# Second pair of PSUM banks for the attention spread, and a new division and order of the context and output stages over the engines

A Trainium2 kernel in raw Bass, reviewed for correctness before it was run.

## The reference

~~~python
import numpy as np
import jax
import jax.numpy as jnp
def _softmax(x, axis=-1):
    return jax.nn.softmax(x, axis=axis)
def _gelu(x):
    return jax.nn.gelu(x, approximate=True)
def _silu(x):
    return jax.nn.silu(x)
def _sigmoid(x):
    return jax.nn.sigmoid(x)
def _layernorm(x, axis=-1, eps=1e-05):
    m = jnp.mean(x, axis=axis, keepdims=True)
    v = jnp.var(x, axis=axis, keepdims=True)
    return (x - m) / jnp.sqrt(v + eps)
def _scatter_add(tgt, idx, src, axis=0):
    return tgt.at[idx].add(src)
def _segment_sum(src, seg, n):
    return jax.ops.segment_sum(src, seg, n)
kernel_name = 'mk_cond_resid_d1_seqx_r4_9310d2'
def setup_inputs(seed: int=0):
    np.random.seed(seed)
    _w = jnp.asarray
    def _rec_inputs():
        import jax
        import jax.numpy as jnp
        _rk = jax.random.key(seed)
        x = -5.722e-05 + 0.9998 * jax.random.normal(jax.random.fold_in(_rk, 1), (8, 256, 256), jnp.float32)
        _lenS = 256 - jax.random.randint(jax.random.fold_in(_rk, 7), (8,), 0, max(1, 256 // 4) + 1, jnp.int32)
        _lenS2 = 256 - jax.random.randint(jax.random.fold_in(_rk, 8), (8,), 0, max(1, 256 // 4) + 1, jnp.int32)
        cond_1024 = -0.0142567 + 1.00875 * jax.random.normal(jax.random.fold_in(_rk, 11), (8, 256), jnp.float32)
        return (x, cond_1024)
    x, cond_1024 = _rec_inputs()
    def _L0_cond_setup():
        import jax, jax.numpy as jnp
        import numpy as np
        MODEL_DIM = 256
        NUM_HEADS = 16
        HEAD_DIM = MODEL_DIM // NUM_HEADS
        BATCH = 16
        KEY_LEN = 1024
        key = jax.random.key(seed)
        ks = jax.random.split(key, 10)
        u = lambda k, shape: jax.random.uniform(k, shape, jnp.float32, -0.5, 0.5)
        return {'hidden_states': jax.random.normal(ks[0], (BATCH, 1, MODEL_DIM), jnp.float32), 'key_value_states': jax.random.normal(ks[1], (BATCH, KEY_LEN, MODEL_DIM), jnp.float32), 'Wq': u(ks[2], (MODEL_DIM, MODEL_DIM)), 'bq': u(ks[3], (MODEL_DIM,)), 'Wk': u(ks[4], (MODEL_DIM, MODEL_DIM)), 'bk': u(ks[5], (MODEL_DIM,)), 'Wv': u(ks[6], (MODEL_DIM, MODEL_DIM)), 'bv': u(ks[7], (MODEL_DIM,)), 'Wo': u(ks[8], (MODEL_DIM, MODEL_DIM)), 'bo': u(ks[9], (MODEL_DIM,))}
    _L0_cond_all = _L0_cond_setup()
    _L0_cond_in = {k: v for k, v in _L0_cond_all.items() if k in ('Wq', 'bq', 'Wk', 'bk', 'Wv', 'bv', 'Wo', 'bo')}
    del _L0_cond_all
    return {'x': x, 'cond_1024': cond_1024, 'L0_cond_Wq': _L0_cond_in['Wq'], 'L0_cond_bq': _L0_cond_in['bq'], 'L0_cond_Wk': _L0_cond_in['Wk'], 'L0_cond_bk': _L0_cond_in['bk'], 'L0_cond_Wv': _L0_cond_in['Wv'], 'L0_cond_bv': _L0_cond_in['bv'], 'L0_cond_Wo': _L0_cond_in['Wo'], 'L0_cond_bo': _L0_cond_in['bo']}
def reference(x, cond_1024, L0_cond_Wq, L0_cond_bq, L0_cond_Wk, L0_cond_bk, L0_cond_Wv, L0_cond_bv, L0_cond_Wo, L0_cond_bo):
    import jax
    import jax.numpy as jnp
    def _L0_cond_ref(hidden_states, key_value_states, Wq, bq, Wk, bk, Wv, bv, Wo, bo):
        import jax, jax.numpy as jnp
        import numpy as np
        MODEL_DIM = 256
        NUM_HEADS = 16
        HEAD_DIM = MODEL_DIM // NUM_HEADS
        BATCH = 16
        KEY_LEN = 1024
        B, K = (key_value_states.shape[0], key_value_states.shape[1])
        H, Dh = (NUM_HEADS, HEAD_DIM)
        q = hidden_states @ Wq.T + bq
        k = key_value_states @ Wk.T + bk
        v = key_value_states @ Wv.T + bv
        q = q.reshape(B, 1, H, Dh).transpose(0, 2, 1, 3)
        k = k.reshape(B, K, H, Dh).transpose(0, 2, 1, 3)
        v = v.reshape(B, K, H, Dh).transpose(0, 2, 1, 3)
        q = q / jnp.sqrt(jnp.asarray(Dh, q.dtype))
        scores = jnp.einsum('bhqd,bhkd->bhqk', q, k)[:, :, 0, :]
        attn = jnp.clip(scores, 0.0, 1.0)
        context = attn[..., None] * v
        context = context.transpose(0, 2, 1, 3).reshape(B, K, H * Dh)
        output = context @ Wo.T + bo
        return output
    x = x + _L0_cond_ref(cond_1024[:, None, :], x, L0_cond_Wq, L0_cond_bq, L0_cond_Wk, L0_cond_bk, L0_cond_Wv, L0_cond_bv, L0_cond_Wo, L0_cond_bo)
    return x
_drawn_inputs = setup_inputs
def setup_inputs(seed=0):
    import zlib
    import numpy as np
    out = dict(_drawn_inputs(seed))
    spreads = {}
    factors = {'L0_cond_bo': 2.819}
    for name, (base, spread) in spreads.items():
        noise = np.random.default_rng([zlib.crc32(name.encode()), seed]).standard_normal(out[name].shape)
        drawn = base * np.exp(spread * noise) if base else spread * noise
        out[name] = jnp.asarray(drawn.astype(out[name].dtype))
    for name, factor in factors.items():
        out[name] = (out[name] * factor).astype(out[name].dtype)
    return out
~~~

## The kernel before

This version passed the check below.

~~~python
from contextlib import ExitStack
import concourse.bass as bass
from concourse import mybir
F32 = mybir.dt.float32
F32R = mybir.dt.float32r
BF16 = mybir.dt.bfloat16
ALU = mybir.AluOpType
ACT = mybir.ActivationFunctionType
P = 128
B, T, D = 8, 256, 256
HEADS, HEAD = 16, 16
K = D // P
N = 512
CHUNKS = B * T // N
BPC = N // T
PAIRS = CHUNKS // 2
HPK = HEADS // K
Q = 32
SLOT = 160
WARM = 9
BQ, BK, BV, BO = 0, K, 2 * K, 3 * K
ONE_HOT = 4 * K
IN_HEAD = ONE_HOT + 2 * HEADS
SMALL = IN_HEAD + HPK
def build(nc, x_t, wq_cond, wk, wv, wo, small, y_t):
    with ExitStack() as ctx:
        def sb(name, shape, dt=F32):
            return ctx.enter_context(nc.sbuf_tensor(name, shape, dt))
        def bank(name):
            return ctx.enter_context(nc.psum_tensor(name, [P, N], F32))
        def sem(name):
            return ctx.enter_context(nc.semaphore(name))
        x_s = sb("x_s", [P, CHUNKS, K, N])
        x_h = sb("x_h", [P, CHUNKS, K, N], F32R)
        x_l = sb("x_l", [P, CHUNKS, K, N], F32R)
        v_s = sb("v_s", [P, CHUNKS, K, N])
        ctx_s = sb("ctx_s", [P, CHUNKS, K, N])
        ctx_h = sb("ctx_h", [P, CHUNKS, K, N], F32R)
        ctx_l = sb("ctx_l", [P, CHUNKS, K, N], F32R)
        y_s = sb("y_s", [P, CHUNKS, K, N])
        wqc_s = sb("wqc_s", [P, K, D + B])
        wk_s = sb("wk_s", [P, K, D])
        wv_s = sb("wv_s", [P, K, D])
        wv_h = sb("wv_h", [P, K, D], F32R)
        wv_l = sb("wv_l", [P, K, D], F32R)
        wo_s = sb("wo_s", [P, K, D])
        wo_h = sb("wo_h", [P, K, D], F32R)
        wo_l = sb("wo_l", [P, K, D], F32R)
        small_s = sb("small_s", [P, SMALL])
        q_s = sb("q_s", [P, K, B])
        q_heads = sb("q_heads", [P, K, B, HPK])
        bk_heads = sb("bk_heads", [P, K, P])
        a_st = sb("a_st", [P, K, B, SLOT], F32R)
        a_flat = a_st[:].rearrange("p k b s -> p k (b s)")
        score_bias = sb("score_bias", [P, PAIRS, BPC])
        low_s = sb("low_s", [P, N])
        sum_s = sb("sum_s", [P, N])
        clip_s = sb("clip_s", [P, N])
        attn = sb("attn", [P, PAIRS, N], F32R)
        spread = sb("spread", [P, 2, K, P], F32R)
        zeros = sb("zeros", [P, N], BF16)
        act_warm = sb("act_warm", [P, 1])
        acc = [[bank(f"acc{c}_{m}") for m in range(K)] for c in range(2)]
        e_ps = [bank(f"e_ps{k}") for k in range(K)]
        s_ps = bank("s_ps")
        p_ps = bank("p_ps")
        q_ps = p_ps[:, 0:K * B].rearrange("p (k b) -> p k b", k=K)
        cb_ps = p_ps[:, 16:16 + B].rearrange("p (r c b) -> p r c b", r=PAIRS, c=2)
        a_ps = p_ps[:, 256:512].rearrange("p (k b h) -> p k b h", k=K, b=B)
        x_in = [[sem(f"x_in{c}_{k}") for k in range(K)] for c in range(CHUNKS)]
        wv_in = [sem(f"wv_in{k}") for k in range(K)]
        wqc_in, wk_in, wo_in, small_in = (sem(s) for s in ("wqc_in", "wk_in", "wo_in", "small_in"))
        zeros_set = sem("zeros_set")
        a_zeroed = sem("a_zeroed")
        bk_zeroed = sem("bk_zeroed")
        bk_set = sem("bk_set")
        wv_high, wv_low, wo_high, wo_low = (sem(s) for s in ("wv_high", "wv_low", "wo_high", "wo_low"))
        xh_done = sem("xh_done")
        xl_done = sem("xl_done")
        xl_pool = sem("xl_pool")
        q_made, q_biased, q_spread = (sem(s) for s in ("q_made", "q_biased", "q_spread"))
        a_made, a_high, a_low = (sem(s) for s in ("a_made", "a_high", "a_low"))
        cb_set = sem("cb_set")
        spread_set = sem("spread_set")
        v_made, v_kept = sem("v_made"), sem("v_kept")
        s_made, s_low, s_sum, s_clip = (sem(s) for s in ("s_made", "s_low", "s_sum", "s_clip"))
        attn_high, attn_low = sem("attn_high"), sem("attn_low")
        e_made = sem("e_made")
        ctx_made, ctx_high, ctx_low = (sem(s) for s in ("ctx_made", "ctx_high", "ctx_low"))
        o_made, o_kept = sem("o_made"), sem("o_kept")
        y_dve, y_pool, y_out = sem("y_dve"), sem("y_pool"), sem("y_out")
        DVE_XL = 2
        LAST = CHUNKS - 1
        HALF = N // 2
        def bias(at, k):
            return small_s[:, at + k:at + k + 1]
        block = ctx.enter_context(nc.Block())
        @block.sync
        def _(sp):
            for k in range(K):
                sp.dma_start(wv_s[:, k, :], wv[:, k, :]).then_inc(wv_in[k], 16)
                sp.dma_start(x_s[:, 0, k, :], x_t[0, :, k, :]).then_inc(x_in[0][k], 16)
            sp.dma_start(wqc_s[:], wq_cond).then_inc(wqc_in, 16)
            sp.dma_start(small_s[:], small).then_inc(small_in, 16)
            for k in range(K):
                sp.dma_start(x_s[:, 1, k, :], x_t[1, :, k, :]).then_inc(x_in[1][k], 16)
            sp.dma_start(wk_s[:], wk).then_inc(wk_in, 16)
            for c in range(2, CHUNKS):
                for k in range(K):
                    sp.dma_start(x_s[:, c, k, :], x_t[c, :, k, :]).then_inc(x_in[c][k], 16)
            sp.dma_start(wo_s[:], wo).then_inc(wo_in, 16)
            for c in range(LAST):
                sp.wait_ge(y_dve, c + 1)
                sp.dma_start(y_t[c, 0], y_s[:, c, 0, :]).then_inc(y_out, 16)
                sp.wait_ge(y_pool, c + 1)
                sp.dma_start(y_t[c, 1], y_s[:, c, 1, :]).then_inc(y_out, 16)
            sp.wait_ge(y_dve, LAST + 1)
            sp.dma_start(y_t[LAST, 0], y_s[:, LAST, 0, :]).then_inc(y_out, 16)
            for h in range(2):
                cols = slice(h * HALF, (h + 1) * HALF)
                sp.wait_ge(y_dve, LAST + 2 + h)
                sp.dma_start(y_t[LAST, 1, :, cols], y_s[:, LAST, 1, cols]).then_inc(y_out, 16)
            sp.wait_ge(y_out, 16 * (2 * CHUNKS + 1))
        @block.gpsimd
        def _(pool):
            pool.memset(a_st[:].bitcast(F32), 0.0).then_inc(a_zeroed, 1)
            pool.memset(bk_heads[:], 0.0).then_inc(bk_zeroed, 1)
            pool.wait_ge(bk_zeroed, 1)
            pool.wait_ge(small_in, 16)
            for k in range(K):
                for par in range(2):
                    at = 2 * Q + par * Q + k * HPK
                    pool.tensor_scalar(bk_heads[:, k, at:at + HPK], small_s[:, IN_HEAD:IN_HEAD + HPK],
                                       bias(BK, k), float(HEAD) ** -0.5, ALU.mult, ALU.mult).then_inc(bk_set, 1)
            for c in range(DVE_XL, CHUNKS):
                for k in range(K):
                    pool.wait_ge(xh_done, K * c + k + 1)
                    pool.tensor_tensor(x_l[:, c, k, :], x_s[:, c, k, :], x_h[:, c, k, :].bitcast(F32),
                                       ALU.subtract).then_inc(xl_pool, 1)
            for c in range(LAST):
                pool.wait_ge(o_kept, c + 1)
                pool.tensor_tensor(y_s[:, c, 1, :], y_s[:, c, 1, :], x_s[:, c, 1, :], ALU.add).then_inc(y_pool, 1)
        @block.scalar
        def _(act):
            def x_high(c, k):
                act.wait_ge(x_in[c][k], 16)
                act.copy(x_h[:, c, k, :], x_s[:, c, k, :]).then_inc(xh_done, 1)
            def keep_v(c):
                for m in range(K):
                    act.wait_ge(v_made, K * c + m + 1)
                    act.activation(v_s[:, c, m, :], acc[c % 2][m][:], ACT.Identity, bias=bias(BV, m)
                                   ).then_inc(v_kept, 1)
            def score_low(r):
                act.wait_ge(s_made, r + 1)
                if r == 0:
                    act.wait_ge(cb_set, 2)
                else:
                    act.wait_ge(s_sum, r)
                for j in range(BPC):
                    act.activation(low_s[2 * Q:, j * T:(j + 1) * T], s_ps[2 * Q:, j * T:(j + 1) * T], ACT.Identity,
                                   bias=score_bias[2 * Q:, r, j:j + 1]).then_inc(s_low, 1)
            def ctx_round(c):
                for k in range(K):
                    act.wait_ge(ctx_made, K * c + k + 1)
                    act.copy(ctx_h[:, c, k, :], ctx_s[:, c, k, :]).then_inc(ctx_high, 1)
            def keep_output(c):
                act.wait_ge(o_made, K * c + 2)
                act.activation(y_s[:, c, 1, :], acc[c % 2][1][:], ACT.Identity, bias=bias(BO, 1)).then_inc(o_kept, 1)
            act.wait_ge(zeros_set, 1)
            act.activation(act_warm[:], zeros[:, 0:1], ACT.Identity)
            for k in range(K):
                act.wait_ge(wv_in[k], 16)
                act.copy(wv_h[:, k, :], wv_s[:, k, :]).then_inc(wv_high, 1)
                x_high(0, k)
            for k in range(K):
                x_high(1, k)
            act.wait_ge(small_in, 16)
            keep_v(0)
            for k in range(K):
                x_high(2, k)
            keep_v(1)
            for k in range(K):
                x_high(3, k)
            act.wait_ge(wo_in, 16)
            act.copy(wo_h[:], wo_s[:]).then_inc(wo_high, 1)
            score_low(0)
            keep_v(2)
            score_low(1)
            ctx_round(0)
            keep_v(3)
            ctx_round(1)
            for c in range(2, CHUNKS):
                keep_output(c - 2)
                ctx_round(c)
            keep_output(LAST - 1)
        @block.vector
        def _(dve):
            def x_low(c, k):
                dve.wait_ge(xh_done, K * c + k + 1)
                dve.tensor_tensor(x_l[:, c, k, :], x_s[:, c, k, :], x_h[:, c, k, :].bitcast(F32),
                                  ALU.subtract).then_inc(xl_done, 1)
            def attention(r):
                half = slice(0, 2 * Q)
                dve.wait_ge(s_low, BPC * (r + 1))
                dve.tensor_tensor(sum_s[half], s_ps[half], low_s[2 * Q:], ALU.add).then_inc(s_sum, 1)
                dve.wait_ge(s_sum, r + 1)
                dve.tensor_scalar(clip_s[half], sum_s[half], 0.0, 1.0, ALU.max, ALU.min).then_inc(s_clip, 1)
                dve.wait_ge(s_clip, r + 1)
                dve.tensor_copy(attn[half, r, :], clip_s[half]).then_inc(attn_high, 1)
                dve.wait_ge(attn_high, r + 1)
                dve.tensor_tensor(attn[2 * Q:, r, :], clip_s[half], attn[half, r, :].bitcast(F32),
                                  ALU.subtract).then_inc(attn_low, 1)
            def context(c):
                for k in range(K):
                    dve.wait_ge(e_made, K * c + k + 1)
                    dve.wait_ge(v_kept, K * c + k + 1)
                    dve.tensor_tensor(ctx_s[:, c, k, :], e_ps[k][:], v_s[:, c, k, :], ALU.mult).then_inc(ctx_made, 1)
                for k in range(K):
                    dve.wait_ge(ctx_high, K * c + k + 1)
                    dve.tensor_tensor(ctx_l[:, c, k, :], ctx_s[:, c, k, :], ctx_h[:, c, k, :].bitcast(F32),
                                      ALU.subtract).then_inc(ctx_low, 1)
            def output(c, m, bank, cols=slice(0, N)):
                dve.scalar_tensor_tensor(y_s[:, c, m, cols], bank[:, cols], bias(BO, m), x_s[:, c, m, cols],
                                         ALU.add, ALU.add).then_inc(y_dve, 1)
            dve.memset(zeros[:], 0.0).then_inc(zeros_set, 1)
            for k in range(K):
                dve.wait_ge(wv_high, k + 1)
                dve.tensor_tensor(wv_l[:, k, :], wv_s[:, k, :], wv_h[:, k, :].bitcast(F32), ALU.subtract
                                  ).then_inc(wv_low, 1)
                x_low(0, k)
            dve.wait_ge(small_in, 16)
            dve.tensor_copy(spread[:].rearrange("p c k (h r) -> p (c k h) r", r=HEAD),
                            small_s[:, ONE_HOT:ONE_HOT + 2 * HEADS].unsqueeze(2).to_broadcast([P, 2 * HEADS, HEAD])
                            ).then_inc(spread_set, 1)
            x_low(1, 0)
            dve.wait_ge(q_made, 1)
            dve.tensor_tensor(q_s[:], q_ps, small_s[:, BQ:BQ + K].unsqueeze(2).to_broadcast([P, K, B]),
                              ALU.add).then_inc(q_biased, 1)
            dve.wait_ge(q_biased, 1)
            dve.scalar_tensor_tensor(
                q_heads[:].rearrange("p k b h -> p (k b) h"),
                q_s[:].rearrange("p k b -> p (k b)").unsqueeze(2).to_broadcast([P, K * B, HPK]), float(HEAD) ** -0.5,
                small_s[:, IN_HEAD:IN_HEAD + HPK].unsqueeze(1).to_broadcast([P, K * B, HPK]),
                ALU.mult, ALU.mult).then_inc(q_spread, 1)
            x_low(1, 1)
            dve.wait_ge(a_made, 1)
            dve.wait_ge(a_zeroed, 1)
            dve.tensor_copy(a_st[:, :, :, 0:HEADS], a_ps).then_inc(a_high, 1)
            dve.wait_ge(a_high, 1)
            dve.tensor_tensor(a_st[:, :, :, 2 * Q:2 * Q + HEADS], a_ps, a_st[:, :, :, 0:HEADS].bitcast(F32),
                              ALU.subtract).then_inc(a_low, 1)
            for par in range(2):
                rows = slice((2 + par) * Q, (3 + par) * Q)
                dve.tensor_copy(score_bias[rows], cb_ps[rows, :, par, :]).then_inc(cb_set, 1)
            attention(0)
            dve.wait_ge(wo_high, 1)
            dve.tensor_tensor(wo_l[:], wo_s[:], wo_h[:].bitcast(F32), ALU.subtract).then_inc(wo_low, 1)
            attention(1)
            context(0)
            context(1)
            for c in range(LAST - 1):
                dve.wait_ge(o_made, K * c + 1)
                output(c, 0, acc[c % 2][0])
                context(c + 2)
            dve.wait_ge(o_made, K * (LAST - 1) + 1)
            output(LAST - 1, 0, acc[(LAST - 1) % 2][0])
            dve.wait_ge(o_made, K * LAST + 1)
            output(LAST, 0, acc[LAST % 2][0])
            for h in range(2):
                dve.wait_ge(o_made, K * LAST + 2 + h)
                output(LAST, 1, e_ps[h], slice(h * HALF, (h + 1) * HALF))
        @block.tensor
        def _(pe):
            def xl_ready(c):
                if c < DVE_XL:
                    pe.wait_ge(xl_done, K * (c + 1))
                else:
                    pe.wait_ge(xl_pool, K * (c + 1 - DVE_XL))
            def value_high(c, k):
                if c == 0:
                    pe.wait_ge(wv_high, k + 1)
                pe.wait_ge(xh_done, K * c + k + 1)
                for m in range(K):
                    pe.matmul(acc[c % 2][m][:], wv_h[:, k, m * P:(m + 1) * P], x_h[:, c, k, :],
                              start=(k == 0), stop=False)
                for m in range(K):
                    if c == 0:
                        pe.wait_ge(wv_low, k + 1)
                    pe.matmul(acc[c % 2][m][:], wv_l[:, k, m * P:(m + 1) * P], x_h[:, c, k, :],
                              start=False, stop=False)
            def value_low(c):
                xl_ready(c)
                for m in range(K):
                    for k in range(K):
                        last = pe.matmul(acc[c % 2][m][:], wv_h[:, k, m * P:(m + 1) * P], x_l[:, c, k, :],
                                         start=False, stop=(k == K - 1))
                    last.then_inc(v_made, 1)
            def query():
                pe.wait_ge(wqc_in, 16)
                for m in range(K):
                    for k in range(K):
                        last = pe.matmul(q_ps[:, m, :], wqc_s[:, k, m * P:(m + 1) * P], wqc_s[:, k, D:D + B],
                                         start=(k == 0), stop=(k == K - 1))
                last.then_inc(q_made, 1)
            def score_weights():
                pe.wait_ge(q_spread, 1)
                pe.wait_ge(wk_in, 16)
                for k in range(K):
                    for j in range(K):
                        pe.matmul(a_ps[:, k, :, j * HPK:(j + 1) * HPK], wk_s[:, j, k * P:(k + 1) * P],
                                  q_heads[:, j], start=True, stop=True)
                pe.wait_ge(bk_set, 2 * K)
                for k in range(K):
                    last = pe.matmul(p_ps[:, 16:16 + B], bk_heads[:, k, :], q_s[:, k, :],
                                     start=(k == 0), stop=(k == K - 1))
                last.then_inc(a_made, 1)
            def scores(r):
                if r == 0:
                    pe.wait_ge(a_low, 1)
                else:
                    pe.wait_ge(s_sum, r)
                for j in range(BPC):
                    for par in range(2):
                        c = 2 * r + par
                        b = c * BPC + j
                        at = b * SLOT - par * Q
                        if j == 0:
                            pe.wait_ge(xh_done, K * (c + 1))
                            xl_ready(c)
                        for x in (x_h, x_l):
                            for k in range(K):
                                last = pe.matmul(s_ps[:, j * T:(j + 1) * T], a_flat[:, k, at:at + P],
                                                 x[:, c, k, j * T:(j + 1) * T],
                                                 start=(par == 0 and x is x_h and k == 0),
                                                 stop=(par == 1 and x is x_l and k == K - 1))
                last.then_inc(s_made, 1)
            def expand(c):
                r = c // 2
                pe.wait_ge(attn_low, r + 1)
                if c == 0:
                    pe.wait_ge(spread_set, 1)
                for k in range(K):
                    if c > 0:
                        pe.wait_ge(ctx_made, K * (c - 1) + k + 1)
                    pe.matmul(e_ps[k][:], spread[:, c % 2, k, :], attn[:, r, :], start=True, stop=True
                              ).then_inc(e_made, 1)
            def project(c):
                if c < 2:
                    pe.wait_ge(v_kept, K * (c + 3))
                else:
                    pe.wait_ge(y_dve, c - 1)
                    pe.wait_ge(o_kept, c - 1)
                for k in range(K):
                    pe.wait_ge(ctx_high, K * c + k + 1)
                    for m in range(K):
                        for n, w in enumerate((wo_h, wo_l)):
                            if c == 0 and k == 0 and m == 0:
                                pe.wait_ge((wo_high, wo_low)[n], 1)
                            pe.matmul(acc[c % 2][m][:], w[:, k, m * P:(m + 1) * P], ctx_h[:, c, k, :],
                                      start=(k == 0 and n == 0), stop=False)
                pe.wait_ge(ctx_low, K * (c + 1))
                for m in range(K):
                    for k in range(K):
                        last = pe.matmul(acc[c % 2][m][:], wo_h[:, k, m * P:(m + 1) * P], ctx_l[:, c, k, :],
                                         start=False, stop=(k == K - 1))
                    last.then_inc(o_made, 1)
            def project_last(m, bank, cols=slice(0, N)):
                c = LAST
                for n, (w, x) in enumerate(((wo_h, ctx_h), (wo_l, ctx_h), (wo_h, ctx_l))):
                    for k in range(K):
                        if m == 0 and n != 1:
                            pe.wait_ge(ctx_high if n == 0 else ctx_low, K * c + k + 1)
                        last = pe.matmul(bank[:, cols], w[:, k, m * P:(m + 1) * P], x[:, c, k, cols],
                                         start=(n == 0 and k == 0), stop=(n == 2 and k == K - 1))
                last.then_inc(o_made, 1)
            pe.wait_ge(zeros_set, 1)
            for _i in range(WARM):
                pe.matmul(s_ps[:], zeros[:, 0:P], zeros[:], start=True, stop=True)
            for k in range(K):
                value_high(0, k)
            value_low(0)
            query()
            value_high(1, 0)
            score_weights()
            value_high(1, 1)
            value_low(1)
            scores(0)
            pe.wait_ge(v_kept, K)
            for k in range(K):
                value_high(2, k)
            value_low(2)
            scores(1)
            expand(0)
            pe.wait_ge(v_kept, 2 * K)
            for k in range(K):
                value_high(3, k)
            value_low(3)
            expand(1)
            for c in range(2, CHUNKS):
                project(c - 2)
                expand(c)
            project(LAST - 1)
            pe.wait_ge(y_dve, LAST - 1)
            project_last(0, acc[LAST % 2][0])
            pe.wait_ge(ctx_made, K * CHUNKS)
            for h in range(2):
                project_last(1, e_ps[h], slice(h * HALF, (h + 1) * HALF))
def kernel(x, cond_1024, L0_cond_Wq, L0_cond_bq, L0_cond_Wk, L0_cond_bk, L0_cond_Wv, L0_cond_bv, L0_cond_Wo,
           L0_cond_bo):
    import numpy as np
    import concourse.bacc as bacc
    from concourse.bass_utils import run_bass_kernel_spmd
    def by_feature(w):
        return np.asarray(w).T.reshape(K, P, -1).transpose(1, 0, 2)
    part = np.arange(P)
    one_hot = (part[:, None] % (2 * Q) == (np.arange(2)[:, None] * Q + np.arange(HEADS)).reshape(1, -1))
    in_head = (part[:, None] // HEAD == np.arange(HPK))
    arrays = {
        "x_t": np.asarray(x).reshape(CHUNKS, N, K, P).transpose(0, 3, 2, 1),
        "wq_cond": np.concatenate([by_feature(L0_cond_Wq), by_feature(cond_1024)], axis=2),
        "wk": np.asarray(L0_cond_Wk).reshape(K, P, D).transpose(1, 0, 2),
        "wv": by_feature(L0_cond_Wv),
        "wo": by_feature(L0_cond_Wo),
        "small": np.concatenate([np.asarray(b).reshape(K, P).T for b in (L0_cond_bq, L0_cond_bk, L0_cond_bv, L0_cond_bo)]
                                + [one_hot.astype(np.float32), in_head.astype(np.float32)], axis=1),
    }
    arrays = {name: np.ascontiguousarray(a) for name, a in arrays.items()}
    nc = bacc.Bacc("TRN2", target_bir_lowering=False, num_devices=1)
    args = [nc.dram_tensor(name, a.shape, F32, kind="ExternalInput").ap() for name, a in arrays.items()]
    y_t = nc.dram_tensor("y_t", (CHUNKS, K, P, N), F32, kind="ExternalOutput").ap()
    build(nc, *args, y_t)
    done = run_bass_kernel_spmd(nc, [arrays], core_ids=[0])
    y = done.results[0]["y_t"]
    return y.transpose(0, 3, 1, 2).reshape(B, T, D)
~~~

## The change

The change lets the spread of attention over head features alternate between two bank pairs, `e_ps` and the score and query banks, which are idle by then. The spread of one chunk no longer has to wait for the product of the chunk just before it to free its banks. The vector engine's stages are split into small steps and interleaved by hand. Two output tiles, (0, 0) and (2, 0), move to ScalarE plus GpSimd, (2, 1) moves to VectorE, and GpSimd also takes over the low part of `wo`. The last two chunks are projected tile by tile so that each output can leave early.

~~~diff
--- before.py
+++ after.py
@@ -63,8 +63,9 @@
         acc = [[bank(f"acc{c}_{m}") for m in range(K)] for c in range(2)]
         e_ps = [bank(f"e_ps{k}") for k in range(K)]
         s_ps = bank("s_ps")
         p_ps = bank("p_ps")
+        spread_ps = [e_ps, [s_ps, p_ps]]
         q_ps = p_ps[:, 0:K * B].rearrange("p (k b) -> p k b", k=K)
         cb_ps = p_ps[:, 16:16 + B].rearrange("p (r c b) -> p r c b", r=PAIRS, c=2)
         a_ps = p_ps[:, 256:512].rearrange("p (k b h) -> p k b h", k=K, b=B)
         x_in = [[sem(f"x_in{c}_{k}") for k in range(K)] for c in range(CHUNKS)]
@@ -90,9 +91,10 @@
         o_made, o_kept = sem("o_made"), sem("o_kept")
         y_dve, y_pool, y_out = sem("y_dve"), sem("y_pool"), sem("y_out")
         DVE_XL = 2
         LAST = CHUNKS - 1
-        HALF = N // 2
+        whole = slice(0, N)
+        halves = (slice(0, N // 2), slice(N // 2, N))
         def bias(at, k):
             return small_s[:, at + k:at + k + 1]
         block = ctx.enter_context(nc.Block())
         @block.sync
@@ -108,19 +110,14 @@
             for c in range(2, CHUNKS):
                 for k in range(K):
                     sp.dma_start(x_s[:, c, k, :], x_t[c, :, k, :]).then_inc(x_in[c][k], 16)
             sp.dma_start(wo_s[:], wo).then_inc(wo_in, 16)
-            for c in range(LAST):
-                sp.wait_ge(y_dve, c + 1)
-                sp.dma_start(y_t[c, 0], y_s[:, c, 0, :]).then_inc(y_out, 16)
-                sp.wait_ge(y_pool, c + 1)
-                sp.dma_start(y_t[c, 1], y_s[:, c, 1, :]).then_inc(y_out, 16)
-            sp.wait_ge(y_dve, LAST + 1)
-            sp.dma_start(y_t[LAST, 0], y_s[:, LAST, 0, :]).then_inc(y_out, 16)
-            for h in range(2):
-                cols = slice(h * HALF, (h + 1) * HALF)
-                sp.wait_ge(y_dve, LAST + 2 + h)
-                sp.dma_start(y_t[LAST, 1, :, cols], y_s[:, LAST, 1, cols]).then_inc(y_out, 16)
+            for done, n, c, m, cols in (
+                    (y_pool, 1, 0, 0, whole), (y_pool, 2, 0, 1, whole), (y_pool, 3, 1, 1, whole), (y_dve, 1, 1, 0, whole),
+                    (y_pool, 4, 2, 0, whole), (y_dve, 2, 2, 1, whole),
+                    (y_dve, 3, 3, 0, whole), (y_dve, 4, 3, 1, halves[0]), (y_dve, 5, 3, 1, halves[1])):
+                sp.wait_ge(done, n)
+                sp.dma_start(y_t[c, m, :, cols], y_s[:, c, m, cols]).then_inc(y_out, 16)
             sp.wait_ge(y_out, 16 * (2 * CHUNKS + 1))
         @block.gpsimd
         def _(pool):
             pool.memset(a_st[:].bitcast(F32), 0.0).then_inc(a_zeroed, 1)
@@ -136,11 +133,13 @@
                 for k in range(K):
                     pool.wait_ge(xh_done, K * c + k + 1)
                     pool.tensor_tensor(x_l[:, c, k, :], x_s[:, c, k, :], x_h[:, c, k, :].bitcast(F32),
                                        ALU.subtract).then_inc(xl_pool, 1)
-            for c in range(LAST):
-                pool.wait_ge(o_kept, c + 1)
-                pool.tensor_tensor(y_s[:, c, 1, :], y_s[:, c, 1, :], x_s[:, c, 1, :], ALU.add).then_inc(y_pool, 1)
+            pool.wait_ge(wo_high, 1)
+            pool.tensor_tensor(wo_l[:], wo_s[:], wo_h[:].bitcast(F32), ALU.subtract).then_inc(wo_low, 1)
+            for n, (c, m) in enumerate(((0, 0), (0, 1), (1, 1), (2, 0))):
+                pool.wait_ge(o_kept, n + 1)
+                pool.tensor_tensor(y_s[:, c, m, :], y_s[:, c, m, :], x_s[:, c, m, :], ALU.add).then_inc(y_pool, 1)
         @block.scalar
         def _(act):
             def x_high(c, k):
                 act.wait_ge(x_in[c][k], 16)
@@ -162,11 +161,11 @@
             def ctx_round(c):
                 for k in range(K):
                     act.wait_ge(ctx_made, K * c + k + 1)
                     act.copy(ctx_h[:, c, k, :], ctx_s[:, c, k, :]).then_inc(ctx_high, 1)
-            def keep_output(c):
-                act.wait_ge(o_made, K * c + 2)
-                act.activation(y_s[:, c, 1, :], acc[c % 2][1][:], ACT.Identity, bias=bias(BO, 1)).then_inc(o_kept, 1)
+            def keep_output(c, m):
+                act.wait_ge(o_made, K * c + m + 1)
+                act.activation(y_s[:, c, m, :], acc[c % 2][m][:], ACT.Identity, bias=bias(BO, m)).then_inc(o_kept, 1)
             act.wait_ge(zeros_set, 1)
             act.activation(act_warm[:], zeros[:, 0:1], ACT.Identity)
             for k in range(K):
                 act.wait_ge(wv_in[k], 16)
@@ -188,39 +187,46 @@
             score_low(1)
             ctx_round(0)
             keep_v(3)
             ctx_round(1)
-            for c in range(2, CHUNKS):
-                keep_output(c - 2)
-                ctx_round(c)
-            keep_output(LAST - 1)
+            keep_output(0, 0)
+            keep_output(0, 1)
+            ctx_round(2)
+            keep_output(1, 1)
+            ctx_round(3)
+            keep_output(2, 0)
         @block.vector
         def _(dve):
             def x_low(c, k):
                 dve.wait_ge(xh_done, K * c + k + 1)
                 dve.tensor_tensor(x_l[:, c, k, :], x_s[:, c, k, :], x_h[:, c, k, :].bitcast(F32),
                                   ALU.subtract).then_inc(xl_done, 1)
-            def attention(r):
-                half = slice(0, 2 * Q)
+            rows = slice(0, 2 * Q)
+            def score_sum(r):
                 dve.wait_ge(s_low, BPC * (r + 1))
-                dve.tensor_tensor(sum_s[half], s_ps[half], low_s[2 * Q:], ALU.add).then_inc(s_sum, 1)
+                dve.tensor_tensor(sum_s[rows], s_ps[rows], low_s[2 * Q:], ALU.add).then_inc(s_sum, 1)
+            def score_clip(r):
                 dve.wait_ge(s_sum, r + 1)
-                dve.tensor_scalar(clip_s[half], sum_s[half], 0.0, 1.0, ALU.max, ALU.min).then_inc(s_clip, 1)
+                dve.tensor_scalar(clip_s[rows], sum_s[rows], 0.0, 1.0, ALU.max, ALU.min).then_inc(s_clip, 1)
+            def score_high(r):
                 dve.wait_ge(s_clip, r + 1)
-                dve.tensor_copy(attn[half, r, :], clip_s[half]).then_inc(attn_high, 1)
+                dve.tensor_copy(attn[rows, r, :], clip_s[rows]).then_inc(attn_high, 1)
+            def score_rest(r):
                 dve.wait_ge(attn_high, r + 1)
-                dve.tensor_tensor(attn[2 * Q:, r, :], clip_s[half], attn[half, r, :].bitcast(F32),
+                dve.tensor_tensor(attn[2 * Q:, r, :], clip_s[rows], attn[rows, r, :].bitcast(F32),
                                   ALU.subtract).then_inc(attn_low, 1)
-            def context(c):
+            def product(c):
                 for k in range(K):
                     dve.wait_ge(e_made, K * c + k + 1)
                     dve.wait_ge(v_kept, K * c + k + 1)
-                    dve.tensor_tensor(ctx_s[:, c, k, :], e_ps[k][:], v_s[:, c, k, :], ALU.mult).then_inc(ctx_made, 1)
-                for k in range(K):
-                    dve.wait_ge(ctx_high, K * c + k + 1)
-                    dve.tensor_tensor(ctx_l[:, c, k, :], ctx_s[:, c, k, :], ctx_h[:, c, k, :].bitcast(F32),
-                                      ALU.subtract).then_inc(ctx_low, 1)
-            def output(c, m, bank, cols=slice(0, N)):
+                    dve.tensor_tensor(ctx_s[:, c, k, :], spread_ps[c % 2][k][:], v_s[:, c, k, :], ALU.mult
+                                      ).then_inc(ctx_made, 1)
+            def context_low(c, k):
+                dve.wait_ge(ctx_high, K * c + k + 1)
+                dve.tensor_tensor(ctx_l[:, c, k, :], ctx_s[:, c, k, :], ctx_h[:, c, k, :].bitcast(F32),
+                                  ALU.subtract).then_inc(ctx_low, 1)
+            def output(n, c, m, bank, cols=whole):
+                dve.wait_ge(o_made, n)
                 dve.scalar_tensor_tensor(y_s[:, c, m, cols], bank[:, cols], bias(BO, m), x_s[:, c, m, cols],
                                          ALU.add, ALU.add).then_inc(y_dve, 1)
             dve.memset(zeros[:], 0.0).then_inc(zeros_set, 1)
             for k in range(K):
@@ -249,27 +255,35 @@
             dve.wait_ge(a_high, 1)
             dve.tensor_tensor(a_st[:, :, :, 2 * Q:2 * Q + HEADS], a_ps, a_st[:, :, :, 0:HEADS].bitcast(F32),
                               ALU.subtract).then_inc(a_low, 1)
             for par in range(2):
-                rows = slice((2 + par) * Q, (3 + par) * Q)
-                dve.tensor_copy(score_bias[rows], cb_ps[rows, :, par, :]).then_inc(cb_set, 1)
-            attention(0)
-            dve.wait_ge(wo_high, 1)
-            dve.tensor_tensor(wo_l[:], wo_s[:], wo_h[:].bitcast(F32), ALU.subtract).then_inc(wo_low, 1)
-            attention(1)
-            context(0)
-            context(1)
-            for c in range(LAST - 1):
-                dve.wait_ge(o_made, K * c + 1)
-                output(c, 0, acc[c % 2][0])
-                context(c + 2)
-            dve.wait_ge(o_made, K * (LAST - 1) + 1)
-            output(LAST - 1, 0, acc[(LAST - 1) % 2][0])
-            dve.wait_ge(o_made, K * LAST + 1)
-            output(LAST, 0, acc[LAST % 2][0])
-            for h in range(2):
-                dve.wait_ge(o_made, K * LAST + 2 + h)
-                output(LAST, 1, e_ps[h], slice(h * HALF, (h + 1) * HALF))
+                low_rows = slice((2 + par) * Q, (3 + par) * Q)
+                dve.tensor_copy(score_bias[low_rows], cb_ps[low_rows, :, par, :]).then_inc(cb_set, 1)
+            score_sum(0)
+            score_clip(0)
+            score_high(0)
+            score_rest(0)
+            product(0)
+            score_sum(1)
+            context_low(0, 0)
+            score_clip(1)
+            context_low(0, 1)
+            score_high(1)
+            product(1)
+            score_rest(1)
+            context_low(1, 0)
+            context_low(1, 1)
+            product(2)
+            context_low(2, 0)
+            context_low(2, 1)
+            product(3)
+            output(3, 1, 0, acc[1][0])
+            context_low(3, 0)
+            context_low(3, 1)
+            output(6, 2, 1, acc[0][1])
+            output(7, 3, 0, acc[1][0])
+            output(8, 3, 1, e_ps[0], halves[0])
+            output(9, 3, 1, e_ps[1], halves[1])
         @block.tensor
         def _(pe):
             def xl_ready(c):
                 if c < DVE_XL:
@@ -338,19 +352,17 @@
                 r = c // 2
                 pe.wait_ge(attn_low, r + 1)
                 if c == 0:
                     pe.wait_ge(spread_set, 1)
-                for k in range(K):
-                    if c > 0:
-                        pe.wait_ge(ctx_made, K * (c - 1) + k + 1)
-                    pe.matmul(e_ps[k][:], spread[:, c % 2, k, :], attn[:, r, :], start=True, stop=True
+                elif c == 1:
+                    pe.wait_ge(s_sum, PAIRS)
+                    pe.wait_ge(cb_set, 2)
+                else:
+                    pe.wait_ge(ctx_made, K * (c - 1))
+                for k in range(K):
+                    pe.matmul(spread_ps[c % 2][k][:], spread[:, c % 2, k, :], attn[:, r, :], start=True, stop=True
                               ).then_inc(e_made, 1)
             def project(c):
-                if c < 2:
-                    pe.wait_ge(v_kept, K * (c + 3))
-                else:
-                    pe.wait_ge(y_dve, c - 1)
-                    pe.wait_ge(o_kept, c - 1)
                 for k in range(K):
                     pe.wait_ge(ctx_high, K * c + k + 1)
                     for m in range(K):
                         for n, w in enumerate((wo_h, wo_l)):
@@ -363,10 +375,9 @@
                     for k in range(K):
                         last = pe.matmul(acc[c % 2][m][:], wo_h[:, k, m * P:(m + 1) * P], ctx_l[:, c, k, :],
                                          start=False, stop=(k == K - 1))
                     last.then_inc(o_made, 1)
-            def project_last(m, bank, cols=slice(0, N)):
-                c = LAST
+            def project_tile(c, m, bank, cols=whole):
                 for n, (w, x) in enumerate(((wo_h, ctx_h), (wo_l, ctx_h), (wo_h, ctx_l))):
                     for k in range(K):
                         if m == 0 and n != 1:
                             pe.wait_ge(ctx_high if n == 0 else ctx_low, K * c + k + 1)
@@ -395,17 +406,22 @@
             for k in range(K):
                 value_high(3, k)
             value_low(3)
             expand(1)
-            for c in range(2, CHUNKS):
-                project(c - 2)
-                expand(c)
-            project(LAST - 1)
-            pe.wait_ge(y_dve, LAST - 1)
-            project_last(0, acc[LAST % 2][0])
-            pe.wait_ge(ctx_made, K * CHUNKS)
+            pe.wait_ge(v_kept, 3 * K)
+            project(0)
+            expand(2)
+            expand(3)
+            pe.wait_ge(v_kept, 4 * K)
+            project(1)
+            pe.wait_ge(o_kept, 2)
+            for m in range(K):
+                project_tile(2, m, acc[0][m])
+            pe.wait_ge(y_dve, 1)
+            project_tile(3, 0, acc[1][0])
+            pe.wait_ge(ctx_made, 3 * K)
             for h in range(2):
-                project_last(1, e_ps[h], slice(h * HALF, (h + 1) * HALF))
+                project_tile(3, 1, e_ps[h], halves[h])
 def kernel(x, cond_1024, L0_cond_Wq, L0_cond_bq, L0_cond_Wk, L0_cond_bk, L0_cond_Wv, L0_cond_bv, L0_cond_Wo,
            L0_cond_bo):
     import numpy as np
     import concourse.bacc as bacc
~~~

## The check

The check is the build for the chip, then a run in the instruction-level simulator with its race detector on. The run must end, and the outputs must be finite and agree with the reference within bounds. The ways it can end:

A. it passes
B. a data race: two accesses to the same memory (SBUF, PSUM or DRAM) that nothing orders, a PSUM bank conflict among them
C. a semaphore race: a wait that different increments can meet, or an increment or clear that is not ordered with a wait and can change what the wait sees
D. deadlock or hang: instructions wait on each other for ever, whether the build finds the cycle, the simulator stops, or the run times out
E. NaN or inf turns up in an output or on the way
F. wrong values: finite, but they differ from the reference by more than the check allows
G. a read of memory that was never written or still holds another tile's data, or an access out of bounds
H. the build refuses the kernel: no space, an operand or instruction that the hardware rules do not allow, or a check of the builder such as low-precision accumulation
I. the chip stops the program with an error

## The review, before the run

The constants are CHUNKS = 4, K = 2, PAIRS = 2 and LAST = 3. All eight PSUM banks are in use, and the change adds no bank and no semaphore.

**Reuse of `s_ps` and `p_ps` (least trusted).** `expand(1)` now overwrites both banks.
- `s_ps` was last read by ScalarE in `score_low(1)` and by VectorE in `score_sum(1)`. PE waits `pe.wait_ge(s_sum, PAIRS)`, that is 2. The second `s_sum` comes from an instruction that had waited for `s_low` 4, so both readers are covered.
- `p_ps` holds `q_ps`, `a_ps` and `cb_ps`. The `q_ps` read is covered by `q_spread`, and the two `a_ps` reads by `a_low`; PE waited for both earlier. The two `cb_ps` reads are covered by `pe.wait_ge(cb_set, 2)`, which needs both increments.
- `expand(3)` reuses the pair after `ctx_made` 4, when `product(1)` is done. `expand(2)` reuses `e_ps` after `ctx_made` 2, when `product(0)` is done.
- `project_tile(3, 1, e_ps[h], …)` waits for `ctx_made` 6, and `product(2)` was the last reader of `e_ps`.

**`acc` banks.**
- `project(0)` waits for `v_kept` 6, after `keep_v(2)`. `project(1)` waits for `v_kept` 8, after `keep_v(3)`.
- `acc[0][0]` and `acc[0][1]` are drained by `keep_output(0, 0)` and `(0, 1)`. `pe.wait_ge(o_kept, 2)` precedes both `project_tile(2, m, …)` calls.
- `acc[1][0]` is drained by `output(3, 1, 0, …)`, and `pe.wait_ge(y_dve, 1)` precedes its reuse. `acc[1][1]` is drained by `keep_output(1, 1)` and is not written again.
- ScalarE and VectorE never read one `acc` bank at the same stage.

**Counts.**
- `o_made`: `project(0)` gives 1 and 2, `project(1)` 3 and 4, chunk 2 gives 5 and 6, chunk 3 gives 7, 8 and 9. ScalarE waits for 1, 2, 4 and 5; VectorE for 3, 6, 7, 8 and 9. Every tile is taken once from the right bank.
- `o_kept` order is (0,0), (0,1), (1,1), (2,0), the same as GpSimd's list.
- `y_pool` reaches 4 and `y_dve` reaches 5. The SP table names each tile with its matching count. It issues nine DMAs, so `y_out` reaches 144 = 16 · 9.
- `e_made` rises in chunk order 0, 1, 2, 3, as `product` expects.
- `project_tile` waits for `ctx_high` and `ctx_low` at 5, 6 for chunk 2 and 7, 8 for chunk 3. The m = 1 calls follow the m = 0 calls, so they need no wait.

**Deadlock.**
- VectorE waits in `score_sum(1)` for `s_low` 4. That needs `scores(1)`, which precedes `expand(0)` on PE and needs `s_sum` 1, `xh_done` 8 and `xl_pool` 4.
- `product(1)` needs `expand(1)`, which needs `s_sum` 2, issued earlier on VectorE.
- `expand(2)` needs `attn_low` 2 from `score_rest(1)`, which precedes `product(2)`.
- `context_low(2, 0)` needs `ctx_round(2)`. On ScalarE that sits behind `keep_output(0, 1)`, which needs `o_made` 2 from `project(0)`, already runnable.
- `context_low(3, 0)` sits behind `keep_output(1, 1)`, which needs `o_made` 4 from `project(1)`. That projection needs only `ctx_low` 4 and `v_kept` 8.
- `project_tile(3, 0)` needs `y_dve` 1, which VectorE issues before `context_low(3, 0)`. No cycle is left.

**SBUF on one engine.**
- Each read after write keeps its wait: `s_sum`, `s_clip`, `attn_high`, and `ctx_high` through ScalarE. The Trainium skill's VectorE page says program order alone does not make such a read safe.
- `score_clip(1)` overwrites `clip_s` after `product(0)`, whose `e_made` wait already implies `attn_low` 1.
- `low_s` is rewritten only after `s_sum` 1.
- `rows` stays 0:64, because the bias loop now uses `low_rows`.

**GpSimd.** `wo_l` follows `wo_high`, which ScalarE issues after `wo_in`, and PE waits for `wo_low`. The operands are all SBUF, so the PSUM page's ban on GpSimd access to PSUM is respected. The F32R subtraction has the form already used for `x_l`.

**`y_s`, shapes and numerics.** GpSimd's and VectorE's `y_s` tiles are disjoint. Both paths compute acc + bo + x as before. `attn[:, 1, :]` has all 128 rows written before `attn_low` 2. No read of unwritten memory appears.

Chances: A 93%, B 2.5%, C 1%, D 1%, E 0.3%, F 1%, G 0.4%, H 0.6%, I 0.2%.

Forecast: A

## The result

The version passed the check.

## Why

The riskiest step is the reuse of `s_ps` and `p_ps` by `expand(1)`. Nothing earlier on PE covers the second score round, because `scores(1)` waited only for `s_sum` 1. The line that closes it is `pe.wait_ge(s_sum, PAIRS)`, that is 2. The second `s_sum` comes from `score_sum(1)`, which had itself waited for `s_low` 4, so the ScalarE and VectorE reads of `s_ps` are both over. With a 1 there, the wait would already be met, and PE could overwrite scores still being read (not run).

`p_ps` is safe because its readers finished earlier: `q_ps` before `q_spread`, `a_ps` before `a_low`, and `cb_ps` before `cb_set` 2.

The two bank pairs alternate by `spread_ps[c % 2]`, and PE and VectorE use the same index. So `expand(c)` must wait for the product two chunks back, as `pe.wait_ge(ctx_made, K * (c - 1))` does: 2 for chunk 2 and 4 for chunk 3.

In the output banks, `acc[1][0]` passes from `output(3, 1, 0, acc[1][0])` on VectorE to `project_tile(3, 0, acc[1][0])` on PE. `pe.wait_ge(y_dve, 1)` is needed here. The tile's own first wait, `ctx_high` 7, needs nothing later on VectorE than `product(3)`, which VectorE issues before that output. Without the wait, PE could write the bank during the read (not run).

The hand-made orders avoid cycles at these two tight places, among others:

- On VectorE, `score_rest(1)` stands before `product(2)`. With `product(2)` first and `score_rest(1)` after it, VectorE would wait at `product(2)` for `e_made` 5. PE's `expand(2)` would wait for `attn_low` 2, held by the later `score_rest(1)` (not run).
- On GpSimd, the `wo_l` subtraction stands before the output adds. With the adds first, GpSimd would wait for `o_kept` 1, which needs `project(0)`. PE would wait there for `wo_low`, which GpSimd would issue only later (not run).

The counts agree. `o_made` runs to 9: 2 + 2 + 2 + 1 + 2. GpSimd's list repeats ScalarE's `keep_output` order, `y_dve` reaches 5, and the nine stores give 144, which is `16 * (2 * CHUNKS + 1)`.

A Python detail also matters. The new helpers read `rows` from the enclosing function when they are called. The bias loop formerly assigned that name; it now uses `low_rows`. Otherwise `rows` would have ended as 96:128, against 64 rows of `low_s[2 * Q:]` (not run).

The passing run does not show which waits are necessary. By reading, some repeat what is already known: `score_low(0)` waited for `cb_set` 2 before `s_sum` could reach 2. Also, `project_tile(2, …)` has waited for `ctx_high` 6 before `pe.wait_ge(ctx_made, 3 * K)`. No run leaves one out, and none shows whether the new order is faster.

## On a chip

No chip run is shown. The Trainium skill's PSUM page says that two engines in one bank and quadrant at once raise a collision error; the semaphore waits in the code order these accesses, and the simulator's race detector agrees. Timing, including how the added GpSimd work shares SBUF ports with VectorE, stays open.

## The review in hindsight

The review was right. The deciding step was to list the last readers of `s_ps` and `p_ps` and tie each to a wait: "The second `s_sum` comes from an instruction that had waited for `s_low` 4, so both readers are covered." That closed the place where the change gives the score and query banks a second use. The per-tile count of `o_made`, the check that GpSimd's list follows ScalarE's order and the check of the SP table closed the wrong-tile risk.

It also noticed that `rows` "stays 0:64, because the bias loop now uses `low_rows`", an easy name clash to miss.

Two gaps are small. It did not separate the PE waits that carry the order, such as `y_dve` 1, from those that earlier waits already imply, such as `ctx_made` 6. It also traced the VectorE and ScalarE orders for cycles but left out GpSimd's position of `wo_l` ahead of the output adds. Neither affects the forecast.

## What to carry to other kernels

When a bank gets a second use, list every last reader of its first use on every engine, and check that the new writer's wait count includes the final reading round. When work moves between engines or is interleaved by hand, recount each semaphore in the producer's new order and match every consumer list to it, entry by entry. Then check, in each engine's code order, that no wait depends on something that engine issues only later.
